# A change to a kernel

A Trainium2 kernel in raw Bass. Each change is traced through the code before it is run; then its result is given, and at the end why.

## The inputs

From the reference program:

~~~python
kernel_name = 'mk_xattn_seq_d4_seqx_r4_e2b37e'
~~~

The reference program's inputs, by name, type and shape:

~~~text
x: float32 [2, 1024, 256]
ctx_1024: float32 [2, 77, 256]
itok_BxS_0_255: int32 [2, 1024]
mask_Bx1x1xS2_if1: int32 [2, 1, 1, 77]
L0_xattn_w_qkv: float32 [256, 768]
L0_xattn_b_qkv: float32 [768]
L0_xattn_w_ckv: float32 [256, 512]
L0_xattn_b_ckv: float32 [512]
L0_xattn_g1: float32 [256]
L0_xattn_be1: float32 [256]
L0_xattn_g2: float32 [256]
L0_xattn_be2: float32 [256]
L0_xattn_gf: float32 [256]
L0_xattn_bf: float32 [256]
L0_xattn_w1: float32 [256, 1024]
L0_xattn_b1: float32 [1024]
L0_xattn_w2: float32 [1024, 256]
L0_xattn_b2: float32 [256]
L1_xattn_Wq: float32 [3, 256, 256]
L1_xattn_bq: float32 [3, 256]
L1_xattn_Wk: float32 [3, 256, 256]
L1_xattn_bk: float32 [3, 256]
L1_xattn_Wv: float32 [3, 256, 256]
L1_xattn_bv: float32 [3, 256]
L1_xattn_gamma: float32 [3, 256]
L1_xattn_beta: float32 [3, 256]
L1_xattn_Wff: float32 [3, 256, 256]
L1_xattn_bff: float32 [3, 256]
L2_xattn_gamma_q: float32 [256]
L2_xattn_gamma_kv: float32 [256]
L2_xattn_Wq: float32 [256, 256]
L2_xattn_Wk: float32 [256, 256]
L2_xattn_Wv: float32 [256, 256]
L2_xattn_Wo: float32 [256, 256]
L3_xattn_wv: float32 [16, 16]
L3_xattn_wk: float32 [16, 16]
L3_xattn_wq: float32 [16, 16]
L3_xattn_w_out: float32 [256, 256]
L3_xattn_b_out: float32 [256]
L3_xattn_g1: float32 [256]
L3_xattn_beta1: float32 [256]
L3_xattn_w_ff1: float32 [256, 1024]
L3_xattn_b_ff1: float32 [1024]
L3_xattn_w_ff2: float32 [1024, 256]
L3_xattn_b_ff2: float32 [256]
L3_xattn_g2: float32 [256]
L3_xattn_beta2: float32 [256]
~~~

## The kernel

This version passes the check below. Parts that the changes do not touch are left out, as marked.

~~~python
from contextlib import ExitStack
import concourse.bass as bass
from concourse import mybir
F32 = mybir.dt.float32
F32R = mybir.dt.float32r
BF16 = mybir.dt.bfloat16
I32 = mybir.dt.int32
ALU = mybir.AluOpType
ACT = mybir.ActivationFunctionType
AX = mybir.AxisListType
ds = bass.ds
B, T, D, F, SC = 2, 1024, 256, 1024, 77
P = 128
TOK = B * T
NT = TOK // P
TB = T // P
CH = 512
NC = TOK // CH
KT = D // P
# ... lines 20 to 22 left out
COLS = {"L0q": 0, "L0k": 2, "L0c": 4, "L0f": 6, "L1q": 14, "L1k": 20, "L3f": 26, "g1": 34, "be1": 36,
        "gf": 38, "bf": 40, "gamma": 42, "beta": 48, "gq": 54, "L3g1": 56, "L3beta1": 58}
NCOLS = 60
MASKED = -1.0e37
# ... lines 27 to 36 stand in the diff
        (self.x, self.w0, self.w1a, self.w1b, self.w1c, self.w2, self.w3, self.ctx, self.masks, self.cleared,
         self.out) = s[0:11]
        self.x_chunks = s[11:15]
class NormSems:
    def __init__(self, s):
        self.step, self.var_ready, self.std_ready, self.scale_ready, self.normed, self.weighted, self.finished = s
class TurnSems:
    def __init__(self, s):
        self.turned, self.taken = s
class SquareSems:
    def __init__(self, s):
        self.product2, self.taken2 = s
class FeedForwardSems:
    def __init__(self, s):
        self.hid_product, self.hid_ready, self.hid_high, self.hid_split, self.hid_used, self.added, \
            self.x_high, self.x_split = s
class SplitSems:
    def __init__(self, s):
        self.w_high, = s
class KeyMaskSems:
    def __init__(self, s):
# ... lines 58 to 65 stand in the diff
         self.max_ready, self.max_split, self.cleared, self.summed, self.denominated, self.tile_summed) = s[0:13]
        self.loaded = s[13:20]
        self.rows_sent = s[20:23]
class WindowSems:
    def __init__(self, s):
        (self.ctx_moments, self.ctx_rooted, self.ctx_scaled, self.ctx_turned, self.ctx_taken, self.kv_product,
         self.kv_copied, self.kv_split, self.moments, self.rooted, self.scaled, self.turned, self.taken, self.q_product,
# ... lines 73 to 80 stand in the diff
class KeyTile:
    def __init__(self, c, kind, j, diag, q0, first, last, index):
        self.c, self.kind, self.j, self.diag, self.q0 = c, kind, j, diag, q0
        self.first, self.last, self.index = first, last, index
class Attention:
    def __init__(self, dh, n, ctx, self_keys, causal, window, scale, masked, query_mask):
        self.dh, self.n, self.ctx, self.self, self.causal = dh, n, ctx, self_keys, causal
        self.window, self.scale, self.masked, self.query_mask = window, scale, masked, query_mask
class Weights:
    def __init__(self, qkv=None, ckv=None, w1=None, w2=None, out=None, bd=None):
        self.qkv, self.ckv, self.w1, self.w2, self.out, self.bd = qkv, ckv, w1, w2, out, bd
# ... lines 92 to 94 left out
def program(nc, ctx, a, out):
    def sb(name, shape, dt=F32):
        return ctx.enter_context(nc.sbuf_tensor(name, shape, dt))
    def lasting(prefix, n):
        return [ctx.enter_context(nc.semaphore(f"{prefix}_{i}")) for i in range(n)]
    sets = [[ctx.enter_context(nc.semaphore(f"set{r}_{i}")) for i in range(SEMAPHORES)] for r in range(3)]
    taken = {}
    def sems(stage, kind, count):
        n = taken.get(stage, 0)
        taken[stage] = n + count
        assert taken[stage] <= SEMAPHORES
        return kind(sets[stage % 3][n:n + count])
    def dram(name, shape, dt):
        return nc.dram_tensor(name, shape, dt, kind="Internal").ap()
    X = sb("x_res", [P, NT, D])
    Y = sb("y_tok", [P, NT * D])
# ... lines 111 to 115 left out
    STK = sb("stacks", [P, 2, 8192], F32R)
    VS = sb("v_group", [P, 2, 1152])
    OT = sb("o_feat", [P, CH])
    OD = sb("o_denom", [64, CH])
    SCR = sb("scratch", [P, CH])
    MB = sb("mask_rows", [P, TOK], BF16)
    COL = sb("cols", [P, NCOLS])
    CTXN = sb("ctx_tok", [P, B, D])
    CTXT = sb("ctx_feat", [P, KT, B * SC])
    ID = sb("ident", [P, P])
    IDB = sb("ident_bf", [P, P], BF16)
# ... lines 127 to 134 left out
    RS = sb("rstd", [P, NT])
    NB = sb("minus_mean_rstd", [P, NT])
# ... lines 137 to 144 stand in the diff
    KB = sb("key_bias", [P, NT])
    QM = sb("query_mask", [P, NT])
# ... lines 147 to 151 left out
    PS = ctx.enter_context(nc.psum_tensor("banks", [P, 8, CH], F32))
    X2 = X[:, :, :].rearrange("p t d -> p (t d)")
    Y3 = Y[:, :].rearrange("p (t d) -> p t d", d=D)
# ... lines 155 to 163 stand in the diff
    V16 = dram("v16", (B, 4, P, 9, 128), F32)
    V64 = dram("v64", (B, 2, P, 8, 128), F32)
    KM = dram("key_mask_row", (NT, P), BF16)
    stage_done = ctx.enter_context(nc.semaphore("stage_done"))
    stages = {}
    def next_stage(e, who):
# ... lines 170 to 172 left out
        if who == "gpsimd":
            for sem in sets[(stages[who] - 1) % 3]:
                e.sem_clear(sem)
    def need(e, sem, value):
        if not (isinstance(value, int) and value <= 0):
            e.wait_ge(sem, value)
# ... lines 179 to 255 left out
    def ln_steps(e, s, src, mode, eps, add=None, weighted=None, arrived=None):
# ... lines 257 to 294 left out
    def ln_vector(e, s, src, mode, eps, add=None, weighted=None, arrived=None):
# ... lines 296 to 320 left out
    def ln_scalar(e, s, src, dst, mode, tn=None, cols=None):
# ... lines 322 to 328 left out
    def turn_chunk(e, s, c, src, ready=None):
# ... lines 330 to 337 left out
    def take_turned(e, s, c, cols=None):
        for k in range(KT):
# ... lines 340 to 342 left out
            e.activation(XTF[:, k, c * CH:(c + 1) * CH], PS[:, 4 + n % 4, :], ACT.Identity,
                         scale=1.0 if scale is None else COL[:, scale + k:scale + k + 1],
                         bias=0.0 if bias is None else COL[:, bias + k:bias + k + 1]).then_inc(s.taken, 1)
    def turn_tensor(e, s, src, ready=None):
# ... lines 347 to 351 left out
    def turn_square_tensor(e, tn, sq, w, src, ready=None):
# ... lines 353 to 360 left out
    def turn_ctx_tensor(e, s, src, ready=None, value=1):
# ... lines 362 to 367 left out
    def turn_ctx_scalar(e, s):
        e.wait_ge(s.turned, B * KT)
        e.activation(CTXT[:, :, :].rearrange("p k (b n) -> p k b n", b=B),
# ... lines 371 to 383 stand in the diff
            for it in feat:
                yield True, it, nf
# ... lines 386 to 389 left out
    def project_tensor(e, s, sections):
        for is_feature, it, i in in_order(sections):
            if is_feature:
# ... lines 393 to 395 left out
                m.then_inc(s.product, 1)
            else:
                need(e, s.v_taken, i - 3)
                for sl, mms in it.mms:
# ... lines 400 to 406 stand in the diff
            e.wait_ge(s.product, i + 1)
            need(e, s.split, i - 1)
# ... lines 409 to 433 stand in the diff
            else:
                r = v.row[0:v.p, :].rearrange("p (h w) -> p h w", h=hv)
                e.tensor_tensor(dst, src, r, ALU.add).then_inc(s.v_taken, 1)
            if relu:
                e.wait_ge(s.v_taken, i + 1)
                e.tensor_scalar(dst, dst, 0.0, None, ALU.max).then_inc(s.v_ready, 1)
        for is_feature, it, i in in_order(sections):
            if not is_feature:
# ... lines 442 to 457 stand in the diff
            for u in range(4):
                need(e, s.v_stored[u], 16 * ((val + 3 - u) // 4))
        loads, feat, val = [], 0, 0
        for k, (f, v) in enumerate(sections[:-1]):
            feat, val = feat + len(f), val + len(v)
            loads.append((feat + val + 1, load_context if k == 0 and not A.self else load_first, feat, val))
        nf = nv = 0
        pieces = [0] * len(loads)
        def load(k, upto):
            if pieces[k] == 0:
                stored_after(*loads[k][2:])
                if k == 0:
                    e.wait_ge(A.s.cleared, 1)
            while pieces[k] < upto:
                loads[k][1](e, A, pieces[k])
                pieces[k] += 1
# ... lines 474 to 480 stand in the diff
                e.wait_ge(s.v_ready if relu else s.v_taken, i + 1)
                e.dma_start(it.dst, VT[i % 4][0:it.p, 0:it.g * 128].rearrange("p (g w) -> p g w", g=it.g))\
                    .then_inc(s.v_stored[i % 4], 16)
                nv += 1
            for k, x in enumerate(loads):
                if number + 1 >= x[0] and pieces[k] < LOAD_PIECES:
                    load(k, pieces[k] + 1)
        for k in range(len(loads)):
            if pieces[k] < LOAD_PIECES:
# ... lines 490 to 496 stand in the diff
            c = b * (T // CH) + half
            for m in range(KT):
                if diag:
                    mms = [(w, XTF[:, m, c * CH:(c + 1) * CH])]
                else:
# ... lines 502 to 508 stand in the diff
        for m in range(KT):
            if diag:
                mms = [(w, CTXT[:, m, :])]
            else:
# ... lines 513 to 522 stand in the diff
    c2_dst = lambda m: C2[:, m * P:(m + 1) * P].rearrange("k f b n -> f k (b n)")
    def v_items(b, w, off, rowv, dst, ngroup, tile0):
        its = []
        for t in range(b * TB, (b + 1) * TB):
            mms = [(XTF[:, k, t * P:(t + 1) * P], w[:, k, off:off + D]) for k in range(KT)]
            its.append(ValueItem(mms=[(slice(0, D), mms)], p=P, row=rowv, g=ngroup,
                                       dst=dst[b, :, :, t % TB + tile0, :].rearrange("g p w -> p g w")))
        return its
    def vc_items(w, off, rowv, dst, ngroup, diag=False):
# ... lines 532 to 541 left out
    def attention(stage, dh, groups, ctx_keys=False, self_keys=False, causal=False, window=False, scale=1.0,
                  masked=False, query_mask=False, constants_kept=False):
        A = Attention(dh=dh, n=groups, ctx=ctx_keys, self_keys=self_keys, causal=causal, window=window, scale=scale,
                            masked=masked, query_mask=query_mask)
        A.sums = dh == 64 and self_keys
        A.s = sems(stage, AttentionSems, 23)
        A.nh = 4 if dh == 16 else 2
        A.slots = (3 if self_keys else 7) if dh == 16 else (2 if self_keys else 3)
        A.turn = 3
        A.loop = self_keys and not masked
        A.ahead = 1 if self_keys else 2
        A.pairs = A.nh // 2
        A.tiles = []
        for c in range(2):
            n_self = 0 if not self_keys else 4 * (c + 1) if causal else TB
            keys = [("ctx", 0)] * ctx_keys + [("self", j) for j in range(n_self)]
            keys.sort(key=lambda x: (x[0] == "self") + (x[0] == "self" and not (causal and x[1] >= 4 * c)))
            for i, (kind, j) in enumerate(keys):
                diag = causal and kind == "self" and j >= 4 * c
                A.tiles.append(KeyTile(c=c, kind=kind, j=j, diag=diag, q0=P * (j - 4 * c) if diag else 0,
                                               first=i == 0, last=i == len(keys) - 1, index=len(A.tiles)))
        A.nt = len(A.tiles)
        A.nt0 = sum(t.c == 0 for t in A.tiles)
# ... lines 565 to 585 stand in the diff
        def products(dg):
            return [("A", dg, i) for i in range(len(A.chunks))]
        m = [("M", 1, 0)] * (not A.window)
# ... lines 589 to 613 left out
        first = sum(count(k) for k in range(-1, r))
# ... lines 615 to 643 left out
    def slot16(A, u):
        if A.self:
            at = u * (2048 + 2 * (P + T))
# ... lines 647 to 654 stand in the diff
                    for i in range(4)]
        q = [STK1[:, u * 4096 + 2048 * i:u * 4096 + 2048 * (i + 1)] for i in range(2)]
# ... lines 657 to 684 stand in the diff
                e.dma_start(V_SLOTS[u][0:SC, 0:128], v[g * P:g * P + SC, 0:128]).then_inc(sem, 16)
        else:
            qa, qb, ka, kb = (x.bitcast(F32) for x in slot64(A, u))
            def rows(parts, part):
                return parts[part, g * P:(g + 1) * P, :].rearrange("(h d) n -> d h n", h=2)
# ... lines 690 to 696 left out
            for piece, dst, src in loads:
                if piece in pieces:
                    e.dma_start(dst, src).then_inc(A.s.loaded[u + 2] if A.self and piece >= 2 else sem, 16)
    def load_context(e, A, piece):
        sem = A.s.loaded[0]
        if piece == 3:
            V = V16 if A.dh == 16 else V64
# ... lines 704 to 714 stand in the diff
            for b in range(B):
                e.dma_start(dst[:, 4 * b:4 * b + 4, 0:SC],
                            C2[part, :, b].rearrange("(h d) n -> d h n", d=64)).then_inc(sem, 16)
# ... lines 718 to 720 left out
    def attention_sync(e, A):
# ... lines 722 to 726 left out
        def send_rows(g):
            u = slot_of(A, g)
            e.wait_ge(s.loaded[u], loaded_value(A, 0, g))
# ... lines 730 to 741 stand in the diff
            load(g)
        if not A.window:
# ... lines 744 to 750 left out
    def fill(e, where, value):
        e.memset(where, value)
        e.drain()
    def clear_slots(e, A):
        s = A.s
        if A.ctx:
            for u in range(A.slots if A.self else 1):
                fill(e, V_SLOTS[u][:, 0:P] if A.self else VS1[:, 0:A.n * P], 0.0)
# ... lines 759 to 769 stand in the diff
                if A.self or u == 0:
                    if A.ctx:
                        fill(e, ka[:, :, :], 0.0)
# ... lines 773 to 776 left out
    def attention_gpsimd(e, A):
        s = A.s
        for r in range(A.n if A.sums else 0):
            for t in A.tiles:
                e.wait_ge(s.p_ready, r * A.steps + t.index + 1)
# ... lines 782 to 791 left out
    def attention_tensor(e, A):
        s = A.s
        def chunk(w, dg, k, n, bank, i, r):
            need(e, s.chunk_free, n - 1)
            if w == "A":
                v = slot_of(A, r + dg)
                if k == 0:
# ... lines 799 to 816 stand in the diff
                    for qt, half in qt:
# ... lines 818 to 825 stand in the diff
                                         skip_group_check=True)
            elif w == "M":
                e.wait_ge(s.max_ready, i * A.turn + (r + dg + 1))
                m = e.transpose(PS[0:A.nh * TB, bank, 0:P], MX[:, 0:A.nh * TB], ID[:, :])
            else:
                e.wait_ge(s.copied, (i * A.turn + (r + dg)) * 2 + (k + 1))
                rows = OT[:, :] if w == "E" else OD[:, :]
# ... lines 833 to 836 left out
        def scores(t, pair, heads, i, r):
# ... lines 838 to 840 left out
            for hh in heads:
                h, bank = 2 * pair + hh, 2 * (st % 2) + hh
                o = PS[:, bank, 0:CH - t.q0]
# ... lines 844 to 852 stand in the diff
                else:
# ... lines 854 to 860 left out
        def with_v(t, i, r):
            e.wait_ge(s.p_ready, (i * A.turn + r) * A.steps + (t.index + 1) * A.pairs)
            if t.first:
                need(e, s.copied, (i * A.turn + r - 1) * 2 + (t.c + 1) if A.dh == 16 else (i * A.turn + r) * 2 + t.c)
            bank = 4 + t.c if A.dh == 16 else 4
# ... lines 866 to 877 left out
        def denominators(g, c):
            e.wait_ge(s.summed, 2 * g + c + 1)
            need(e, s.copied, 2 * g + c)
            for h in range(2):
                m = e.matmul(PS[32 * h:32 * (h + 1), 5, :], ONES[:, :], PSUMS[:, c, h, :], start=True, stop=True,
                             skip_group_check=True)
            m.then_inc(s.denominated, 1)
        def run(i, r):
# ... lines 886 to 894 left out
                return
# ... lines 896 to 902 stand in the diff
                pieces = []
# ... lines 904 to 909 left out
                chunks = [x for x in work[idx] if x[0] != "C"]
# ... lines 911 to 918 left out
    def attention_scalar(e, A):
        s = A.s
        def run(i, r):
# ... lines 922 to 924 left out
            for t in A.tiles:
                for pair in range(A.pairs):
                    st = t.index * A.pairs + pair
                    e.wait_ge(s.gated if A.window else s.s_ready, g * A.steps + (st + 1))
# ... lines 929 to 943 left out
    def attention_vector(e, A):
        s = A.s
        maxp = MXP[:, 0:A.nh * TB * 3].rearrange("p (h t s) -> p h t s", h=A.nh, t=TB)
# ... lines 947 to 949 left out
        def gate(t, r, g):
            st = t.index * A.pairs + r
            e.wait_ge(s.s_ready, g * A.steps + (st + 1))
# ... lines 953 to 956 left out
        def part_of_max(i, n, bank, g):
# ... lines 958 to 961 left out
            if kind == "ctx":
                src = PS[:, bank, 0:qt * 80].rearrange("p (j n) -> p j n", j=qt)[:, :, 0:SC]
                if A.masked and A.dh == 64:
# ... lines 965 to 968 left out
                    src = tmp
                e.tensor_reduce(maxf[:, h:h + qt, 2], src, AX.X, ALU.max).then_inc(s.chunk_free, 1)
            elif A.masked:
                qt, half = qt[0]
                k0 = g // (A.n // B) * T + half * CH
# ... lines 974 to 985 stand in the diff
                    .then_inc(s.max_ready, 1)
# ... lines 987 to 1005 stand in the diff
                e.tensor_scalar(rc, den, 1e-6, None, ALU.max)
# ... lines 1007 to 1014 left out
        def output(w, n, bank, g, c):
            if w == "D":
                den = PS[:, bank, 0:256].rearrange("p (j h w) -> p j h w", j=4, h=2)[:, :, :, 0]
                reciprocal(den, g, c).then_inc(s.chunk_free, 1)
# ... lines 1019 to 1028 left out
            e.tensor_tensor(dst, o[:, :, :, 0:A.dh], rc, ALU.mult).then_inc(s.chunk_free, 1)
# ... lines 1030 to 1170 left out
    def square_vector(e, s, bias=None, leaky=None):
# ... lines 1172 to 1441 left out
    L = [6 + 4 * l for l in range(3)]
    at0 = attention(3, 16, 8, ctx_keys=True, self_keys=True, causal=True, scale=0.25)
    at1 = [attention(L[0] + 2, 64, 4, ctx_keys=True, scale=0.125, masked=True, query_mask=True)] + \
          [attention(L[l] + 2, 64, 4, self_keys=True, scale=0.125, masked=True, query_mask=True, constants_kept=l == 2)
           for l in (1, 2)]
    at3 = attention(21, 16, 8, ctx_keys=True, scale=0.0625, masked=True)
    p0, p1, p3 = project(2), [project(l + 1) for l in L], project(20)
# ... lines 1449 to 1457 left out
    sp0, sp3 = sems(4, SplitSems, 1), sems(23, SplitSems, 1)
    W0_FF, W3_FF = WA[:, 2560:6656], WA[:, 0:4096]
    ID_F, RELU = ACT.Identity, ACT.Relu
    bv0, bcv0 = row(RA, ROWS_L0, "bv"), row(RA, ROWS_L0, "bcv")
    sections0 = [(q_items(b, W0.qkv, 0, q3_dst, COLS["L0q"], ID_F) + q_items(b, W0.qkv, D, k3_dst, COLS["L0k"], ID_F),
                  v_items(b, W0.qkv, 2 * D, bv0, V16, 4, 1)) for b in range(B)]
    sections0[0] = (c_items(W0.ckv, 0, c3_dst, COLS["L0c"], ID_F) + sections0[0][0],
                    vc_items(W0.ckv, D, bcv0, V16, 4) + sections0[0][1])
    sections1 = []
# ... lines 1467 to 1475 left out
    sections3 = [(c_items(W3.bd[4], 0, c3_dst, None, ID_F, diag=True), vc_items(W3.bd[2], 0, None, V16, 4, diag=True)),
# ... lines 1477 to 1482 left out
    def _(e):
        nxt = lambda: next_stage(e, "sync")
        load_sync(e)
        nxt()
# ... lines 1487 to 1493 stand in the diff
        nxt()
        nxt()
        nxt()
        for l in range(3):
# ... lines 1498 to 1502 left out
            e.dma_start(km.rearrange("(t p) -> t p", p=p), KZB[0:n, 0:p]).then_inc(m.stored, 16)
            e.wait_ge(m.stored, 16)
            e.dma_start(MB[:, 0:n * p], km.partition_broadcast(P)).then_inc(m.spread, 16)
# ... lines 1506 to 1512 stand in the diff
            if l == 2:
                e.dma_start(IDX, a["idx"].rearrange("b t -> (b t)").partition_broadcast(P)).then_inc(ld.masks, 16)
# ... lines 1515 to 1521 left out
                load_block2(e)
        e.wait_ge(ld.w2, 64)
# ... lines 1524 to 1530 stand in the diff
        nxt()
        nxt()
        o = out.rearrange("b (t p) d -> p (b t) d", p=P)
        for c in range(NC):
            e.wait_ge(ln3o.finished, c + 1)
            e.dma_start(o[:, 4 * c:4 * c + 4, :], X[:, 4 * c:4 * c + 4, :]).then_inc(ld.out, 16)
# ... lines 1537 to 1613 left out
    def _(e):
        nxt = lambda: next_stage(e, "scalar")
        nxt()
# ... lines 1617 to 1623 stand in the diff
        split_weights_scalar(e, sp0, W0_FF)
        ln_scalar(e, ln02, X, Y3, "layer")
# ... lines 1626 to 1629 left out
        for l in range(3):
            turn_scalar(e, tn1[l])
            n, p = (B, SC) if l == 0 else (NT, P)
# ... lines 1633 to 1639 stand in the diff
            ln_scalar(e, ln1[l], X, Y3, "unbiased", tn1f[l], col("gamma", "beta", l))
# ... lines 1641 to 1643 left out
        window_scalar(e, wd)
# ... lines 1645 to 1651 stand in the diff
        turn_scalar(e, tn3o)
# ... lines 1653 to 1658 left out
    def _(e):
        nxt = lambda: next_stage(e, "vector")
# ... lines 1661 to 1667 stand in the diff
        ln_vector(e, ln02, X, "layer", 1e-5, add=Y3, weighted=(Y3, row(RA, ROWS_L0, "be2")))
# ... lines 1669 to 1673 left out
        for l in range(3):
# ... lines 1675 to 1681 stand in the diff
            ln_vector(e, ln1[l], X, "unbiased", 1e-8, add=Y3, weighted=(X, row(RB, ROWS_L1, f"beta{l}")))
            e.drain()
            square_vector(e, sq1[l], leaky=row(RB, ROWS_L1, f"bff{l}"))
            nxt()
        window_vector(e, wd)
        nxt()
# ... lines 1688 to 1694 stand in the diff
        square_vector(e, sq3, bias=r3("bout"))
        nxt()
# ... lines 1697 to 1736 left out
~~~

## The check

Each version is built for the chip and then run in the instruction-level simulator with its race detector on. The run must end, and the outputs must be finite and agree with the reference within bounds. A version can fail by a data race, a semaphore race, a deadlock, NaN or inf, wrong values, a read of memory that it has not written, or a refusal by the build. The simulator fills memory that was never written with NaN and refuses most reads of bytes that still belong to an earlier tile.

## Change 1, to the kernel above

~~~diff
--- before.py
+++ after.py
@@ -27,10 +27,10 @@
 NEG1 = -4294967296.0
 NEG3_ROUND = -9.972771014849226e+19
 LOWEST = -3.0e38
-Q_RUNS = [(0, 3), (0, 2), (0, 1)]
-K_RUNS = [(0, 3), (1, 3), (2, 3)]
-K16 = 96
-M_ROWS = 3
+Q_RUNS = [0, 1, 0]
+K_RUNS = [0, 0, 1]
+K16 = 48
+M_ROWS = 2
 SEMAPHORES = 25
 class LoadSems:
     def __init__(self, s):
@@ -58,8 +58,8 @@
         self.row_ready, self.turned, self.row_cast, self.stored, self.spread = s
 class ProjectSems:
     def __init__(self, s):
-        self.product, self.evacuated, self.split, self.step, self.v_product, self.v_taken, self.v_ready = s[0:7]
-        self.stored, self.v_stored, self.first_part = s[7:11], s[11:15], s[15]
+        self.product, self.evacuated, self.split, self.v_product, self.v_taken, self.v_ready = s[0:6]
+        self.stored, self.v_stored, self.first_part = s[6:10], s[10:14], s[14]
 class AttentionSems:
     def __init__(self, s):
         (self.s_ready, self.p_ready, self.gated, self.pv_tile, self.copied, self.chunk_ready, self.chunk_free,
@@ -73,8 +73,8 @@
          self.q_taken, self.k_gathered, self.k_used, self.v_gathered, self.v_taken, self.weighed, self.summed,
          self.o_turned, self.o_taken, self.o_product, self.added) = s
 class FeatureItem:
-    def __init__(self, mms, n, func, bias, reverse, dst):
-        self.mms, self.n, self.func, self.bias, self.reverse, self.dst = mms, n, func, bias, reverse, dst
+    def __init__(self, mms, n, func, bias, dst):
+        self.mms, self.n, self.func, self.bias, self.dst = mms, n, func, bias, dst
 class ValueItem:
     def __init__(self, mms, p, row, g, dst):
         self.mms, self.p, self.row, self.g, self.dst = mms, p, row, g, dst
@@ -137,8 +137,7 @@
     MXP = sb("max_parts", [P, 96])
     MX = sb("max_rows", [P, 32])
     MT = sb("neg_max", [32, P])
-    MP = sb("neg_max_parts", [32, 3, 3, P], BF16)
-    MPR = sb("neg_max_parts_r", [16, 3, 2, P], F32R)
+    MPR = sb("neg_max_parts_r", [32, 3, 2, P], F32R)
     RC = sb("recip", [P, 16])
     KC = sb("ctx_key_sum", [P, B])
     KZ = sb("key_zero", [P, NT])
@@ -155,9 +154,9 @@
     XTF = XT[:, :].rearrange("p (k n) -> p k n", k=KT)
     PSUMS = XT[:, :].rearrange("p (c r h n) -> p c r h n", c=2, r=2, h=2)[:, :, 1]
     PB = XT[:, :].rearrange("p (s r h n) -> p s r h n", s=2, r=2, h=2)
-    Q3 = dram("q_parts", (B * 2, 3, 16, 8, T), BF16)
-    K3 = dram("k_parts", (B * 2, 3, 16, 8, T), BF16)
-    C3 = dram("kctx_parts", (3, 16, 8, 2, B, SC), BF16)
+    Q3 = dram("q_parts", (2, B * 2, 16, 8, T), F32)
+    K3 = dram("k_parts", (2, B * 2, 16, 8, T), F32)
+    C3 = dram("kctx_parts", (2, 16, 8, 2, B, SC), F32)
     Q2 = dram("q_parts_r", (2, B * D, T), F32)
     K2 = dram("k_parts_r", (2, B * D, T), F32)
     C2 = dram("kctx_parts_r", (2, D, B, SC), F32)
@@ -371,13 +370,12 @@
                      PS[:, 3, :].rearrange("p (k b n) -> p k b n", k=KT, b=B)[:, :, :, 0:SC],
                      ACT.Copy).then_inc(s.taken, 1)
     RBUF = Y[:, 0:1024].rearrange("p (s n) -> p s n", s=2)
-    P3 = Y[:, 1024:4096].bitcast(BF16).rearrange("p (s k n) -> p s k n", s=4, k=3)
-    P2 = [x.rearrange("p (k n) -> p k n", k=2) for x in
-          [Y[:, 1024 * i:1024 * (i + 1)].bitcast(F32R) for i in (1, 2, 3)] + [STK[:, 1, 0:1024]]]
+    P2 = [Y[:, 1024 * i:1024 * (i + 1)].bitcast(F32R).rearrange("p (k n) -> p k n", k=2) for i in (1, 2, 3)]
+    P2_LAST = {16: STK[:, 1, 7168:8192].rearrange("p (k n) -> p k n", k=2),
+               64: STK[:, 1, 0:1024].rearrange("p (k n) -> p k n", k=2)}
     VT = [SCR[:, :], OT[:, :], VS[:, 1, P:P + CH], VS[:, 1, P + CH:P + 2 * CH]]
-    def part(parts, it, i, k):
-        k = parts - 1 - k if it.reverse else k
-        return (P3[:, i % 4] if parts == 3 else P2[i % 4])[:, k, 0:it.n]
+    def part(A, it, i, k):
+        return (P2 + [P2_LAST[A.dh]])[i % 4][:, k, 0:it.n]
     def in_order(sections):
         nf = nv = 0
         for feat, vals in sections:
@@ -400,7 +398,7 @@
                     for j, (l, r) in enumerate(mms):
                         m = e.matmul(PS[0:it.p, 4 + i % 4, sl], l, r, start=(j == 0), stop=(j == len(mms) - 1))
                 m.then_inc(s.v_product, 1)
-    def project_scalar(e, s, sections, parts):
+    def project_scalar(e, s, sections, A):
         for is_feature, it, i in in_order(sections):
             if not is_feature:
                 continue
@@ -409,25 +407,19 @@
             e.activation(RBUF[:, i % 2, 0:it.n], PS[:, i % 4, 0:it.n], it.func, bias=it.bias).then_inc(s.evacuated, 1)
             if i >= 4:
                 e.wait_ge(s.stored[i % 4], 16 * (i // 4))
-            e.activation(part(parts, it, i, 0), PS[:, i % 4, 0:it.n], it.func, bias=it.bias).then_inc(s.first_part, 1)
-    def project_vector(e, s, sections, parts, relu):
-        steps = 0
-        def step(ins):
-            nonlocal steps
-            ins.then_inc(s.step, 1)
-            steps += 1
-            e.wait_ge(s.step, steps)
-        vw = 32 if parts == 3 else 64
-        hv = D // (16 if parts == 3 else 64)
-        if parts == 3:
-            for v in VT[1:min(4, sum(len(x[1]) for x in sections))]:
+            e.activation(part(A, it, i, 0), PS[:, i % 4, 0:it.n], it.func, bias=it.bias).then_inc(s.first_part, 1)
+    def project_vector(e, s, sections, A, relu):
+        vw = 32 if A.dh == 16 else 64
+        hv = D // A.dh
+        if A.dh == 16:
+            for v in VT[0:min(4, sum(len(x[1]) for x in sections))]:
                 e.memset(v, 1.0)
-            step(e.memset(VT[0], 1.0))
+            e.drain()
         def value(v, i):
             e.wait_ge(s.v_product, i + 1)
             if i >= 4:
                 e.wait_ge(s.v_stored[i % 4], 16 * (i // 4))
-            dst = VT[i % 4][0:v.p, 0:hv * vw].rearrange("p (h w) -> p h w", w=vw)[:, :, 0:D // hv]
+            dst = VT[i % 4][0:v.p, 0:hv * vw].rearrange("p (h w) -> p h w", w=vw)[:, :, 0:A.dh]
             src = PS[0:v.p, 4 + i % 4, 0:D].rearrange("p (h w) -> p h w", h=hv)
             if v.row is None:
                 e.tensor_copy(dst, src).then_inc(s.v_taken, 1)
@@ -442,16 +434,9 @@
                 value(it, i)
                 continue
             e.wait_ge(s.first_part, i + 1)
-            r = RBUF[:, i % 2, 0:it.n]
-            p1 = part(parts, it, i, 0)
-            if parts == 3:
-                p2, p3 = (part(parts, it, i, k) for k in (1, 2))
-                step(e.tensor_tensor(r, r, p1, ALU.subtract))
-                step(e.tensor_copy(p2, r))
-                e.tensor_tensor(p3, r, p2, ALU.subtract).then_inc(s.split, 1)
-            else:
-                e.tensor_tensor(part(parts, it, i, 1), r, p1.bitcast(F32), ALU.subtract).then_inc(s.split, 1)
-    def project_sync(e, s, sections, parts, relu, A):
+            e.tensor_tensor(part(A, it, i, 1), RBUF[:, i % 2, 0:it.n], part(A, it, i, 0).bitcast(F32), ALU.subtract)\
+                .then_inc(s.split, 1)
+    def project_sync(e, s, sections, relu, A):
         def stored_after(feat, val):
             for u in range(4):
                 need(e, s.stored[u], 16 * ((feat + 3 - u) // 4))
@@ -474,7 +459,7 @@
         for number, (is_feature, it, i) in enumerate(in_order(sections)):
             if is_feature:
                 e.wait_ge(s.split, i + 1)
-                src = P3[:, i % 4] if parts == 3 else P2[i % 4].bitcast(F32)
+                src = (P2 + [P2_LAST[A.dh]])[i % 4].bitcast(F32)
                 e.dma_start(it.dst, src[:, :, 0:it.n]).then_inc(s.stored[i % 4], 16)
                 nf += 1
             else:
@@ -490,7 +475,7 @@
                 load(k, LOAD_PIECES)
         stored_after(nf, nv)
     def project(stage):
-        return sems(stage, ProjectSems, 16)
+        return sems(stage, ProjectSems, 15)
     def q_items(b, w, off, dst, bias, func, diag=False):
         its = []
         for half in range(T // CH):
@@ -502,7 +487,7 @@
                     mms = [(w[:, k, off + m * P:off + (m + 1) * P], XTF[:, k, c * CH:(c + 1) * CH]) for k in range(KT)]
                 its.append(FeatureItem(
                     mms=mms, n=CH, func=func, bias=0.0 if bias is None else COL[:, bias + m:bias + m + 1],
-                    reverse=dst is k3_dst, dst=dst(b, m)[:, :, half * CH:(half + 1) * CH]))
+                    dst=dst(b, m)[:, :, half * CH:(half + 1) * CH]))
         return its
     def c_items(w, off, dst, bias, func, diag=False):
         its = []
@@ -513,10 +498,10 @@
                 mms = [(w[:, k, off + m * P:off + (m + 1) * P], CTXT[:, k, :]) for k in range(KT)]
             its.append(FeatureItem(
                 mms=mms, n=B * SC, func=func, bias=0.0 if bias is None else COL[:, bias + m:bias + m + 1],
-                reverse=dst is c3_dst, dst=dst(m)))
+                dst=dst(m)))
         return its
-    q3_dst = lambda b, m: Q3[b * 2 + m].rearrange("k d h n -> (d h) k n")
-    k3_dst = lambda b, m: K3[b * 2 + m].rearrange("k d h n -> (d h) k n")
+    q3_dst = lambda b, m: Q3[:, b * 2 + m].rearrange("k d h n -> (d h) k n")
+    k3_dst = lambda b, m: K3[:, b * 2 + m].rearrange("k d h n -> (d h) k n")
     c3_dst = lambda m: C3[:, :, :, m].rearrange("k d h b n -> (d h) k (b n)")
     q2_dst = lambda b, m: Q2[:, b * D + m * P:b * D + (m + 1) * P, :].rearrange("k f n -> f k n")
     k2_dst = lambda b, m: K2[:, b * D + m * P:b * D + (m + 1) * P, :].rearrange("k f n -> f k n")
@@ -565,21 +550,26 @@
         A.steps = A.nt * A.pairs
         A.chunks = []
         if ctx_keys and not window:
-            n, size = A.nh * TB, 5 if self_keys else 6
-            A.chunks += [("ctx", i, min(size, n - i), 0) for i in range(0, n, size)]
+            if dh == 16:
+                A.chunks += [("ctx", h * TB + t, 4, 0) for k in range(A.pairs) for t in (0, 4) for h in (2 * k, 2 * k + 1)]
+                if self_keys:
+                    A.chunks[-1:] = [("ctx", 3 * TB + t, 2, 0) for t in (4, 6)]
+            else:
+                A.chunks += [("ctx", i, min(6, A.nh * TB - i), 0) for i in range(0, A.nh * TB, 6)]
         if self_keys:
             products = [[(i, half)] for i in range(TB) for half in range(2)]
             if causal:
-                products = [[(i, 0)] for i in range(3, TB)] + [[(7, 1)], [(0, 0), (2, 0)], [(4, 1), (6, 1)], [(1, 0), (5, 1)]]
-            A.chunks += [("self", h, p, 0) for h in range(A.nh) for p in products]
+                products = [[(i, 0)] for i in range(3, TB)] + [[(7, 1)], [(2, 0)], [(6, 1)], [(0, 0), (4, 1)], [(1, 0), (5, 1)]]
+            A.chunks += [("self", 2 * k + hh, p, 0) for k in range(A.pairs) for p in products for hh in range(2)] if dh == 16 else \
+                [("self", h, p, 0) for h in range(A.nh) for p in products]
         A.outs = ("E",) if dh == 16 else ("D", "E")
-        A.parts = 3 if dh == 16 else 2
+        A.row_sends = 8 if dh == 16 else 2
         A.work = [order(A, r) for r in range(-1, A.n + 1)]
-        q_loads, kv_loads = (3, 4 * (ctx_keys + self_keys)) if dh == 16 else (3, 4)
+        q_loads, kv_loads = (6, 6 * (ctx_keys + self_keys) + 2) if dh == 16 else (3, 4)
         A.loads = q_loads + kv_loads * self_keys
         if dh == 64 and self_keys:
             A.loads = 4
-        A.first_loads = (4 if dh == 16 else 7) * (not self_keys)
+        A.first_loads = 7 * (not self_keys)
         A.constants_kept = constants_kept
         return A
     def order(A, r):
@@ -647,8 +637,9 @@
             q, k = STK1[:, at:at + 2048], STK1[:, at + 2048:at + 2048 + 2 * (P + T)]
         else:
             q, k = STK1[:, (u + 1) * 2048:(u + 2) * 2048], STK1[:, 0:2048]
-        return q.bitcast(BF16).rearrange("p (h n) -> p h n", h=4), \
-            k.bitcast(BF16).rearrange("p (h n) -> p h n", h=4 if A.self else 32)
+        return q.rearrange("p (h n) -> p h n", h=2), k.rearrange("p (h n) -> p h n", h=2 if A.self else 16)
+    def rows16(h, n):
+        return slice(64 * (h % 2), 64 * (h % 2) + n)
     def slot64(A, u):
         if A.self:
             return [STK1[:, u * 8192 + 2048 * i:u * 8192 + 2048 * (i + 1)].rearrange("p (h n) -> p h n", h=2)
@@ -657,28 +648,27 @@
         return [x.rearrange("p (h n) -> p h n", h=2) for x in q] + \
             [STK1[:, 12288 + 1024 * i:12288 + 1024 * (i + 1)].rearrange("p (h n) -> p h n", h=8) for i in range(2)]
     def head_of_k(A, g, h):
-        if A.self:
-            return h
-        return g * A.nh + h if A.dh == 64 else (4 * (g % 2) + h) * 2 * B + g // 2 % 2 * B + g // 4
+        if A.dh == 64:
+            return h if A.self else g * A.nh + h
+        return h // 2 if A.self else (2 * (g % 2) + h // 2) * 2 * B + g // 2 % 2 * B + g // 4
     def slot_v(A, g, u):
         return V_SLOTS[u] if A.self else VS1[:, g * P:(g + 1) * P]
     def load_group(e, A, g, u, pieces=(0, 1, 2, 3)):
         sem = A.s.loaded[u]
         if A.dh == 16:
-            q, k = slot16(A, u)
-            row = 0
-            for piece, ((q0, q1), (k0, k1)) in enumerate(zip(Q_RUNS, K_RUNS)):
-                sl = slice(row, row + 16 * (q1 - q0))
-                row = sl.stop
-                if piece not in pieces:
+            q, k = (x.bitcast(F32) for x in slot16(A, u))
+            for run in pieces:
+                if run == 3:
                     continue
-                def rows(parts, a, b):
-                    return parts[g // 2, a:b, :, 4 * (g % 2):4 * (g % 2) + 4, :].rearrange("k d h n -> (k d) h n")
-                context = C3[k0:k1, :, 4 * (g % 2):4 * (g % 2) + 4, g // 2 % 2, g // 4].rearrange("k d h n -> (k d) h n")
-                e.dma_start(q[sl, :, :], rows(Q3, q0, q1)).then_inc(sem, 16)
-                if A.self:
-                    e.dma_start(k[sl, :, P:P + T], rows(K3, k0, k1)).then_inc(sem, 16)
-                    e.dma_start(k[sl, :, 0:SC], context).then_inc(sem, 16)
+                for hh in range(2):
+                    sl = slice(64 * hh + 16 * run, 64 * hh + 16 * (run + 1))
+                    def rows(parts, part):
+                        return parts[part, g // 2, :, 4 * (g % 2):4 * (g % 2) + 4].rearrange("d (k s) n -> s d k n", s=2)[hh]
+                    e.dma_start(q[sl, :, :], rows(Q3, Q_RUNS[run])).then_inc(sem, 16)
+                    if A.self:
+                        context = C3[K_RUNS[run], :, 4 * (g % 2):4 * (g % 2) + 4, g // 2 % 2, g // 4]
+                        e.dma_start(k[sl, :, P:P + T], rows(K3, K_RUNS[run])).then_inc(sem, 16)
+                        e.dma_start(k[sl, :, 0:SC], context.rearrange("d (k s) n -> s d k n", s=2)[hh]).then_inc(sem, 16)
             if A.self and 3 in pieces:
                 v = V16.rearrange("b g p t w -> (b g p) (t w)")
                 e.dma_start(V_SLOTS[u][:, 128:1152], v[g * P:(g + 1) * P, 128:1152]).then_inc(sem, 16)
@@ -704,11 +694,11 @@
             e.dma_start(VS1[0:SC, 0:A.n * P].rearrange("p (g w) -> p g w", g=A.n),
                         V.rearrange("b g p t w -> p (b g) t w")[0:SC, :, 0, :]).then_inc(sem, 16)
         elif A.dh == 16:
-            k = slot16(A, 0)[1]
-            row = sum(16 * (k1 - k0) for k0, k1 in K_RUNS[:piece])
-            k0, k1 = K_RUNS[piece]
-            e.dma_start(k[row:row + 16 * (k1 - k0), :, 0:SC],
-                        C3[k0:k1].rearrange("k d h m b n -> (k d) (h m b) n")).then_inc(sem, 16)
+            k = slot16(A, 0)[1].bitcast(F32)
+            for hh in range(2):
+                dst = k[64 * hh + 16 * piece:64 * hh + 16 * (piece + 1)].rearrange("p (h q) n -> p h q n", h=4)
+                src = C3[K_RUNS[piece]].rearrange("d (h s) m b n -> s d h (m b) n", s=2)
+                e.dma_start(dst[:, :, :, 0:SC], src[hh]).then_inc(sem, 16)
         else:
             ka, kb = (x.bitcast(F32) for x in slot64(A, 0)[2:])
             dst, part = [(ka[0:64], 0), (ka[64:P], 0), (kb[0:64], 1)][piece]
@@ -730,12 +720,15 @@
             if A.self and A.dh == 64:
                 e.wait_ge(s.loaded[u + 2], (g // A.slots + 1) * 48)
             e.wait_ge(s.max_split, g + 1)
-            for part in range(A.parts):
+            for part in range(2):
                 if A.dh == 16:
-                    dst, src = slot16(A, u)[0][K16 + part:K16 + part + 1], MP[0:32, g % 3, part, :]
+                    for h in range(4):
+                        dst = slot16(A, u)[0][64 * (h % 2) + K16 + part:64 * (h % 2) + K16 + part + 1, h // 2, :].bitcast(F32)
+                        e.dma_start(dst.rearrange("o (t n) -> o t n", n=P),
+                                    MPR[TB * h:TB * (h + 1), g % 3, part, :].bitcast(F32)).then_inc(s.rows_sent[g % 3], 16)
                 else:
                     dst, src = slot64(A, u)[1][64 + part:65 + part].bitcast(F32), MPR[0:16, g % 3, part, :].bitcast(F32)
-                e.dma_start(dst.rearrange("o h (t n) -> o (h t) n", n=P), src).then_inc(s.rows_sent[g % 3], 16)
+                    e.dma_start(dst.rearrange("o h (t n) -> o (h t) n", n=P), src).then_inc(s.rows_sent[g % 3], 16)
         first = 1 if A.self else 2
         lead = A.slots - 1 if A.self else 3
         for g in range(1, first + 1):
@@ -759,11 +752,12 @@
         for u in range(0 if A.constants_kept else A.slots):
             if A.dh == 16:
                 if A.self or u == 0:
-                    k = slot16(A, u)[1]
+                    k = slot16(A, u)[1].bitcast(F32)
                     fill(e, k[:, :, 0:P], 0.0)
-                    fill(e, k[K16:K16 + M_ROWS, :, 0:SC], 1.0)
-                if A.self:
-                    fill(e, k[K16:K16 + M_ROWS, :, P:P + T], 1.0)
+                    for r in (32, 96):
+                        fill(e, k[r:r + 32, :, 0:SC], 1.0)
+                        if A.self:
+                            fill(e, k[r:r + 32, :, P:P + T], 1.0)
             else:
                 qa, qb, ka, kb = (x.bitcast(F32) for x in slot64(A, u))
                 fill(e, qb[64:96, :, :], 0.0)
@@ -799,18 +793,21 @@
                     e.wait_ge(s.loaded[v], loaded_value(A, i, r + dg))
                 kind, h, qt, half = A.chunks[k]
                 q, keys = slot16(A, v) if A.dh == 16 else slot64(A, v)[0::2]
-                rows = K16 if A.dh == 16 else P
+                def rows(h):
+                    return rows16(h, K16) if A.dh == 16 else slice(0, P)
+                def at_q(h):
+                    return h // 2 if A.dh == 16 else h
                 if kind == "ctx":
-                    wide = SC if A.dh == 16 else SC + 1
+                    wide = SC + 1
                     for j in range(qt):
                         hj, tj = divmod(h + j, TB)
                         add_mask = A.masked and A.dh == 16
                         o = PS[:, bank, j * 80:j * 80 + wide]
-                        m = e.matmul(o, q[0:rows, hj, tj * P:(tj + 1) * P],
-                                     keys[0:rows, head_of_k(A, r + dg, hj), 0:wide], start=True, stop=not add_mask, skip_group_check=True)
+                        m = e.matmul(o, q[rows(hj), at_q(hj), tj * P:(tj + 1) * P],
+                                     keys[rows(hj), head_of_k(A, r + dg, hj), 0:wide], start=True, stop=not add_mask, skip_group_check=True)
                         if add_mask:
                             b = (r + dg) // (A.n // B)
-                            m = e.matmul(o, IDB[:, :], MB[:, b * SC:(b + 1) * SC], start=False, stop=True,
+                            m = e.matmul(o[:, 0:SC], IDB[:, :], MB[:, b * SC:(b + 1) * SC], start=False, stop=True,
                                          skip_group_check=True)
                 else:
                     at = 0
@@ -818,8 +815,8 @@
                         wide = min(CH, (qt + 1) * P - half * CH) if A.causal else CH
                         diag = A.causal and qt // 4 == half
                         k0 = half * CH + (P if A.dh == 16 else 0)
-                        m = e.matmul(PS[:, bank, at:at + wide], q[0:rows, h, qt * P:(qt + 1) * P],
-                                     keys[0:rows, h, k0:k0 + wide], start=True, stop=not diag, skip_group_check=True)
+                        m = e.matmul(PS[:, bank, at:at + wide], q[rows(h), at_q(h), qt * P:(qt + 1) * P],
+                                     keys[rows(h), at_q(h), k0:k0 + wide], start=True, stop=not diag, skip_group_check=True)
                         at += wide
                         if diag:
                             m = e.matmul(PS[:, bank, at - P:at], IDB[:, :], CM_S[:, :], start=False, stop=True,
@@ -844,9 +841,9 @@
                 qs = slice(t.c * CH + t.q0, (t.c + 1) * CH)
                 if A.dh == 16:
                     q, k = slot16(A, slot_of(A, r))
-                    rows = K16 + M_ROWS * (not A.window)
+                    rows = rows16(h, K16 + M_ROWS)
                     k0 = 0 if t.kind == "ctx" else P + t.j * P
-                    m = e.matmul(o, k[0:rows, head_of_k(A, r, h), k0:k0 + P], q[0:rows, h, qs], start=True, stop=not t.diag,
+                    m = e.matmul(o, k[rows, head_of_k(A, r, h), k0:k0 + P], q[rows, h // 2, qs], start=True, stop=not t.diag,
                                  skip_group_check=True)
                     if t.diag:
                         m = e.matmul(PS[:, bank, 0:P], IDB[:, :], CM_T[:, :], start=False, stop=True, skip_group_check=True)
@@ -896,7 +893,7 @@
             if A.self and A.dh == 64:
                 e.wait_ge(s.loaded[slot_of(A, r) + 2], (r // A.slots + 1) * 48)
             if not A.window:
-                e.wait_ge(s.rows_sent[r % 3], (i + (r // 3 + 1)) * (16 * A.parts))
+                e.wait_ge(s.rows_sent[r % 3], (i + (r // 3 + 1)) * (16 * A.row_sends))
             for idx in range(A.nt + 1):
                 if A.sums and (idx == A.nt0 + 1 or (idx == 1 and r > 0)):
                     denominators(r - (idx == 1), int(idx == 1))
@@ -974,12 +971,10 @@
                 e.tensor_tensor_reduce(scratch, PS[:, bank, :], MB[:, k0:k0 + CH], 1.0, LOWEST, ALU.add, ALU.max,
                                        maxp[:, h, qt, half:half + 1]).then_inc(s.chunk_free, 1)
             else:
-                at = 0
-                for qt, half in qt:
-                    wide = min(CH, (qt + 1) * P - half * CH)
-                    m = e.tensor_reduce(maxp[:, h, qt, half:half + 1], PS[:, bank, at:at + wide], AX.X, ALU.max)
-                    at += wide
-                m.then_inc(s.chunk_free, 1)
+                first, n = 3 * (h * TB + qt[0][0]) + qt[0][1], len(qt)
+                wide = min(CH, (qt[0][0] + 1) * P - qt[0][1] * CH)
+                e.tensor_reduce(MXP[:, first:first + 13 * (n - 1) + 1:13], PS[:, bank, 0:n * wide].rearrange("p (j w) -> p j w", j=n),
+                                AX.X, ALU.max).then_inc(s.chunk_free, 1)
             if i == len(A.chunks) - 1:
                 e.drain()
                 e.tensor_reduce(MX[:, 0:A.nh * TB].rearrange("p (h t) -> p h t", h=A.nh), maxp, AX.X, ALU.max)\
@@ -987,19 +982,11 @@
         def split_max(v, bank):
             w = A.nh * TB
             mt = MT[0:w, :]
-            p1 = MP[0:w, v, 0, :] if A.dh == 16 else MPR[0:w, v, 0, :]
+            p1 = MPR[0:w, v, 0, :]
             e.tensor_scalar(p1, PS[0:w, bank, 0:P], -1.0, None, ALU.mult)
             e.tensor_scalar(mt, PS[0:w, bank, 0:P], -1.0, None, ALU.mult).then_inc(s.chunk_free, 1)
             e.drain()
-            if A.dh == 16:
-                p2, p3 = (MP[0:w, v, k, :] for k in (1, 2))
-                e.tensor_tensor(mt, mt, p1, ALU.subtract)
-                e.drain()
-                e.tensor_copy(p2, mt)
-                e.drain()
-                e.tensor_tensor(p3, mt, p2, ALU.subtract).then_inc(s.max_split, 1)
-            else:
-                e.tensor_tensor(MPR[0:w, v, 1, :], mt, p1.bitcast(F32), ALU.subtract).then_inc(s.max_split, 1)
+            e.tensor_tensor(MPR[0:w, v, 1, :], mt, p1.bitcast(F32), ALU.subtract).then_inc(s.max_split, 1)
         def reciprocal(den, g, c):
             rc = RC[:, 0:4 * A.nh].rearrange("p (j h) -> p j h", j=4)
             if A.window:
@@ -1487,7 +1474,7 @@
         e.wait_ge(ld.w0, 48)
         load_more(e)
         nxt()
-        project_sync(e, p0, sections0, 3, False, at0)
+        project_sync(e, p0, sections0, False, at0)
         nxt()
         attention_sync(e, at0)
         e.wait_ge(ld.w1c, 32)
@@ -1506,7 +1493,7 @@
             e.wait_ge(m.spread, 16)
             e.wait_ge([ld.w1a, ld.w1b, ld.w1c][l], [80, 64, 96][l])
             nxt()
-            project_sync(e, p1[l], sections1[l], 2, True, at1[l])
+            project_sync(e, p1[l], sections1[l], True, at1[l])
             nxt()
             attention_sync(e, at1[l])
             nxt()
@@ -1524,7 +1511,7 @@
         e.wait_ge(ld.w3, 16 * W3_LOADS)
         nxt()
         nxt()
-        project_sync(e, p3, sections3, 3, False, at3)
+        project_sync(e, p3, sections3, False, at3)
         nxt()
         attention_sync(e, at3)
         nxt()
@@ -1617,7 +1604,7 @@
         turn_ctx_scalar(e, tn0c)
         ln_scalar(e, ln0, X, Y3, "layer", tn0, col("g1", "be1"))
         nxt()
-        project_scalar(e, p0, sections0, 3)
+        project_scalar(e, p0, sections0, at0)
         nxt()
         attention_scalar(e, at0)
         nxt()
@@ -1633,7 +1620,7 @@
             e.wait_ge(m1[l].turned, 1)
             e.activation(KZB[0:n, 0:p], PS[0:n, 0, 0:p], ACT.Copy, scale=NEG1 * 8).then_inc(m1[l].row_cast, 1)
             nxt()
-            project_scalar(e, p1[l], sections1[l], 2)
+            project_scalar(e, p1[l], sections1[l], at1[l])
             nxt()
             attention_scalar(e, at1[l])
             nxt()
@@ -1645,7 +1632,7 @@
         nxt()
         turn_scalar(e, tn3)
         nxt()
-        project_scalar(e, p3, sections3, 3)
+        project_scalar(e, p3, sections3, at3)
         nxt()
         attention_scalar(e, at3)
         nxt()
@@ -1661,7 +1648,7 @@
         nxt()
         ln_vector(e, ln0, X, "layer", 1e-5, arrived=ld.x_chunks)
         nxt()
-        project_vector(e, p0, sections0, 3, False)
+        project_vector(e, p0, sections0, at0, False)
         nxt()
         attention_vector(e, at0)
         nxt()
@@ -1675,7 +1662,7 @@
             key_masks_vector(e, l)
             e.drain().then_inc(m1[l].row_ready, 1)
             nxt()
-            project_vector(e, p1[l], sections1[l], 2, True)
+            project_vector(e, p1[l], sections1[l], at1[l], True)
             nxt()
             attention_vector(e, at1[l])
             nxt()
@@ -1688,7 +1675,7 @@
         e.tensor_scalar(MB[:, 0:B * SC], MI[:, 0:B * SC], 0.0, NEG3_ROUND, ALU.is_equal, ALU.mult)
         e.tensor_scalar(KB[0:SC, 0:B], MI[0:SC, B * SC:B * SC + B], 0.0, NEG3_ROUND / 16, ALU.is_equal, ALU.mult)
         nxt()
-        project_vector(e, p3, sections3, 3, False)
+        project_vector(e, p3, sections3, at3, False)
         nxt()
         attention_vector(e, at3)
         nxt()
~~~

### Trace

1. Hunks in order.
- Constants: Q_RUNS, K_RUNS, K16=48, M_ROWS=2.
- ProjectSems loses `step` (15 semaphores left). FeatureItem loses `reverse`.
- SBUF: MP is dropped, MPR grows to 32 partitions.
- DRAM: Q3/K3/C3 become F32 with two parts.
- P3 goes; P2_LAST puts the fourth buffer in STK for dh 16.
- project_*: A replaces `parts`; the split becomes one subtract.
- attention(): new chunk lists, row_sends, load counts, first_loads.
- slot16, rows16, head_of_k, load_group, load_context: heads of odd index move to partitions 64 and up.
- send_rows: four DMAs per part. clear_slots: ones at rows 32..63 and 96..127.
- chunk/scores: row slices per head. part_of_max: one strided reduce. split_max: two parts.
- Call sites pass at0/at1/at3.

2. Semaphore unpacking. `s[0:6]`, `s[6:10]`, `s[10:14]`, `s[14]` make 15, and `sems(stage, ProjectSems, 15)` gives 15. The `step` calls are all gone from the printed project_vector.

3. Product terms. Runs pair (q0,k0), (q1,k0), (q0,k1): high·high, low·high, high·low. Each run has 16 rows, so 48 = K16, and the max parts lie at rows 48 and 49. scores reads `rows16(h, K16 + M_ROWS)`, 50 rows from 0 or 64. Are all 50 written? q rows 0..47 come from load_group, and 48..49 from `64 * (h % 2) + K16 + part`. k rows 48..49 come from the fills at 32..63 and 96..127. Rows 32..47 of the fill are overwritten by run 2, and the loader waits `A.s.cleared`. Every row read has a writer.

4. The projection's fourth buffer. For dh 16 it is STK[:,1,7168:8192], flat columns 15360..16384. at0 slots: u=2 starts at 8704 and ends at 8704+4352=13056, so there is no overlap with fills or early loads. at3: slot 6 is 14336..16384, which does overlap. The fill there touches only `u == 0` (k, 0..2048), and the context goes to k. project_sync ends with `stored_after(nf, nv)`, so later loads into slot 6 follow the stores. The body of load_first is left out; only a load into slot 6 during projection would hurt. Other users of STK in stage 2 are unprinted as well.

5. Projection ordering. Scalar writes RBUF and part 0. Vector waits first_part, subtracts into part 1 and increments split. Sync waits `s.split, i + 1`, then stores. Item 4 reuses buffer 0 after `s.stored[0]` reaches 16. The RBUF wait `need(e, s.split, i - 1)` covers item i-2, whose only reader is now that subtract. The memsets of VT are followed by `e.drain()` before the first value write on the same engine, and sync waits v_taken. That is ordered.

6. DMA counts. at0 group: q 3·2=6, k self 6, k context 6, V 2, total 20; the code gives 6 + 6·2 + 2 = 20. at3 group: q 6, `loads` = 6. Context: three pieces of two DMAs plus one for V = 7 = first_loads; dh 64 has three pieces of B=2 plus one = 7. Rows: 2 parts × 4 heads = 8 = row_sends, and dh 64 sends 2. All agree. Uses of `A.parts` in omitted lines cannot be seen; the printed ones were changed.

7. Row sends. For h=3: dst row 64+48+part, pair 1, viewed [1,8,128]; src MPR[24:32, v, part], [8,128]. MPR rows follow `h t`, since the M transpose takes MX columns h*8+t. Elements match.

8. Indices of k. For g=5, h=3 in at3: head 4·1+3=7, pair index 3, s=1, m=0, b=1. head_of_k: (2+1)·4 + 0 + 1 = 13. load_context places (h=3, m b = 0·2+1) at 3·4+1=13 in partitions 64 and up. They match. Its shapes: src `s d h (m b) n`[hh] is [16,4,4,77], dst is [16,4,4,77]. Here is a DMA with four dims, and these do not collapse alike: the source merges (m b) with n, the destination merges h with q. Every other printed DMA has three or fewer. Could the builder refuse it? No printed line or rule gives a limit on dims, and the Trainium skill does not say one; the shapes are equal and dim 0 alone steps partitions. It stays the open risk.

9. Row tiles. Heads of odd parity now use array rows 64 and up. The Trainium skill's PSUM page warns that TensorE writes from different row tiles of one tiling mode into one bank and quadrant collide. Chunks: each ctx chunk lists tiles of one h (h*8+t, four tiles within 0..3 or 4..7), and each self chunk has one head. Successive chunks: `need(e, s.chunk_free, n - 1)` makes chunk n start after chunk n-2 has been read, which holds two banks apart if chunks alternate; the bank line is omitted. The mask matmul uses all 128 rows, which include both tiles' rows.

10. Chunk coverage. ctx for at0: 8 chunks with the last cut in two, giving 9; t=4..5 and 6..7 of head 3 are covered. Four tiles use 3·80+78=318 columns. Self: half 0 has tiles 3..7, 2, 0, 1; half 1 has 7, 6, 4, 5. That is ten per head, 40 in all, so the total is 49 against 43 before, odd both times; at3 has 8 against 6, even both times. Any bank choice by parity is kept.

11. The merged reduce. (0,0) and (4,1): widths 128 and 640-512=128, MXP columns 0 and 3·4+1=13. (1,0) and (5,1): widths 256 and 256, columns 3 and 16. The step of 13 is right; head 3's last is 75+13=88, below 96. With n=1 the slice is one column. The output [P,n] matches a reduce of [P,n,w]. Diagonal masks: each pair's tiles are diagonal, and the mask goes to `at - P:at` after `at += wide`, at 0..128 then 128..256, or 128..256 then 384..512.

12. The extra context column. `wide = SC + 1` reads k column 77, zeroed by `fill(e, k[:, :, 0:P], 0.0)` and written by no load. The PSUM column is below the next tile's 80, and the maximum reads `0:SC`. The mask adds to `o[:, 0:SC]` only, and MB has 77 columns per batch.

13. split_max. `p1` is F32R from PSUM, mt the full value, part 1 their difference after `e.drain()`. It is the path dh 64 ran, now with 32 rows, and MT has 32. For SBUF, MP's removal is 2304 bytes per partition freed; MPR stays 3072.

14. Weighing. Counts, row indices, bank separation and masks all close on printed lines. The riskiest new access is an odd head's scores at partitions 64..113, closed by the fill at `for r in (32, 96)` and the row sends to 112 and 113. What remains is the four-dim DMA of load_context, a possible build refusal, then unseen users of STK's tail. With no printed line against either, a pass is forecast with real doubt.

Verdict before the run: it passes the check (chance of passing: 62 in 100).

### Result

The version passed the check. It also gave the right result on a Trainium2 chip.

## Why change 1 passed

A near version failed with a data race:

~~~text
PsumBankConflict: PSUM bank conflict (core 0): PE WRITE(banks) and the earlier PE WRITE(banks) both use PSUM bank 7, partitions 0-31, and nothing orders them: the earlier instruction is PE instruction #116 and engine PE is only synchronized with PE instructions through #108. PSUM collision: two Tensor Engine matmuls from different row tiles (stationary operands at SBUF partitions 0 and 64, tiling mode 64x128) write the same PSUM bank quadrant (partitions 0-127 and 0-127) without ordering. The PE array runs different row tiles of one tiling mode concurrently; on trn2 this is NRT error 1004 (PSUM_COLLISION) at 4 or more fp32 columns per matmul and silently wrong sums at 1-2 columns.
[cut]
~~~

From that version to this one:

~~~diff
--- before.py
+++ after.py
@@ -551,10 +551,14 @@
         A.chunks = []
         if ctx_keys and not window:
-            n, size = A.nh * TB, 5 if self_keys else 6
-            A.chunks += [("ctx", i, min(size, n - i), 0) for i in range(0, n, size)]
+            if dh == 16:
+                A.chunks += [("ctx", h * TB + t, 4, 0) for k in range(A.pairs) for t in (0, 4) for h in (2 * k, 2 * k + 1)]
+                if self_keys:
+                    A.chunks[-1:] = [("ctx", 3 * TB + t, 2, 0) for t in (4, 6)]
+            else:
+                A.chunks += [("ctx", i, min(6, A.nh * TB - i), 0) for i in range(0, A.nh * TB, 6)]
         if self_keys:
             products = [[(i, half)] for i in range(TB) for half in range(2)]
             if causal:
-                products = [[(i, 0)] for i in range(3, TB)] + [[(7, 1)], [(0, 0), (2, 0)], [(4, 1), (6, 1)], [(1, 0), (5, 1)]]
+                products = [[(i, 0)] for i in range(3, TB)] + [[(7, 1)], [(2, 0)], [(6, 1)], [(0, 0), (4, 1)], [(1, 0), (5, 1)]]
             A.chunks += [("self", 2 * k + hh, p, 0) for k in range(A.pairs) for p in products for hh in range(2)] if dh == 16 else \
                 [("self", h, p, 0) for h in range(A.nh) for p in products]
@@ -968,10 +972,8 @@
                                        maxp[:, h, qt, half:half + 1]).then_inc(s.chunk_free, 1)
             else:
-                at = 0
-                for qt, half in qt:
-                    wide = min(CH, (qt + 1) * P - half * CH)
-                    m = e.tensor_reduce(maxp[:, h, qt, half:half + 1], PS[:, bank, at:at + wide], AX.X, ALU.max)
-                    at += wide
-                m.then_inc(s.chunk_free, 1)
+                first, n = 3 * (h * TB + qt[0][0]) + qt[0][1], len(qt)
+                wide = min(CH, (qt[0][0] + 1) * P - qt[0][1] * CH)
+                e.tensor_reduce(MXP[:, first:first + 13 * (n - 1) + 1:13], PS[:, bank, 0:n * wide].rearrange("p (j w) -> p j w", j=n),
+                                AX.X, ALU.max).then_inc(s.chunk_free, 1)
             if i == len(A.chunks) - 1:
                 e.drain()
~~~

The easiest break is a bank shared by two row tiles. `rows16` now puts heads of odd index at partitions 64 and up, so their 48-row matmuls use another row tile than even heads. The rule is stated by both the message and the PSUM page: TensorE matmuls from different row tiles of one tiling mode must not write one bank and quadrant unordered. Issue order on PE does not cover that.

What holds is the new context list: `("ctx", h * TB + t, 4, 0)` with `t in (0, 4)`, and `("ctx", 3 * TB + t, 2, 0) for t in (4, 6)`. With TB = 8, every chunk stays inside one head. Each self chunk also carries a single `h`, and `scores` gives each parity its own banks by `2 * (st % 2) + hh`.

The near version cut the tiles by `range(0, n, size)`. With size 5, the chunk from 5 to 9 holds head 0's tiles 5 to 7, then head 1's tiles 0 and 1: partitions 0 and 64 into one `bank`, with no wait between. With size 6, the chunk from 6 to 11 mixes them too. The message reports bank 7 and stationary operands at 0 and 64, likely such a chunk; it does not name the matmuls. The merged `tensor_reduce` does not bear on the conflict.

The trace in hindsight. The forecast was right. Step 9 decided it: it named the row-tile rule and closed it with "each ctx chunk lists tiles of one h". Recounted figures hold: 49 chunks against 43, 8 against 6, 20 loads, 7 first loads, MXP columns 13, 16 and 88, k index 13, 2304 bytes for MP. One sentence goes too far: step 14 says that bank separation closes on printed lines, although step 9 had noted that the bank line of the chunks is omitted; Step 9's claim across chunks rests on the omitted bank line, and step 10's "Any bank choice by parity is kept" is an inference about the same line. Step 4 left the body of load_first and other STK users open. The run settles the four-dimension DMA of step 8, which built, and shows no fault from the STK tail or from bank reuse; the chip result agrees.

To carry over. When heads move to different SBUF partition halves so that their matmuls run as separate row tiles, list the heads that each PSUM bank receives between two waits, and check that every work chunk cut from a flat head-and-tile index stays inside one row tile.
